# A change to a kernel

A Trainium2 kernel in raw Bass. Each change is traced through the code before it is run; then its result is given, and at the end why.

## The inputs

From the reference program:

~~~python
kernel_name = 'mk_xattn_ffn_d1_seqx_r8_cc98d9'
~~~

The reference program's inputs, by name, type and shape:

~~~text
x: float32 [64, 64, 256]
ctx_512: float32 [64, 64, 64]
L0_xattn_Wq: float32 [256, 256]
L0_xattn_Wkv_expand: float32 [512, 64]
L0_xattn_Wout: float32 [256, 256]
L0_ffn_router_w: float32 [64, 256]
L0_ffn_gate_up_proj: float32 [64, 128, 256]
L0_ffn_down_proj: float32 [64, 256, 64]
L0_ffn_shared_gate_w: float32 [64, 256]
L0_ffn_shared_up_w: float32 [64, 256]
L0_ffn_shared_down_w: float32 [256, 64]
L0_ffn_shared_expert_gate_w: float32 [1, 256]
~~~

## The kernel

This version passes the check below. Parts that the changes do not touch are left out, as marked.

~~~python
from contextlib import ExitStack
import concourse.bass as bass
from concourse import mybir
F32 = mybir.dt.float32
BF16 = mybir.dt.bfloat16
I32 = mybir.dt.int32
U32 = mybir.dt.uint32
ALU = mybir.AluOpType
ACT = mybir.ActivationFunctionType
AX = mybir.AxisListType
P = 128
SEQ = 64
D = 256
KC = D // P
L = 64
NH, HD = 16, 16
HP = NH // 2
TOKENS = 64 * SEQ
NB = TOKENS // P
E, I, TOPK = 64, 64, 8
LN_EPS = 1e-5
SCORE_SCALE = HD ** -0.5
PVW = 2 * HD + 2
W8 = I + 1 + I + E
ROW = D + 2
HB = NB // 2
REGION = HB + 1
SPARE = E * REGION
TH = -(-(HB * TOPK + E - 1) // 8) * 8
TILES = 2 * TH
PAIRS = TILES // 2
NP = 4
NS = 8
PAD_FROM, PADS = HB + 6, 8
NOWHERE = 1 << 20
LN_EXP_SET = 6
MASKED = -1e30
REMOVED = -3e38
C_IDENT, C_UPPER, C_CAUSAL, C_EXPERT, C_REGION = 0, P, 2 * P, 2 * P + 4 * SEQ, 2 * P + 4 * SEQ + E
C_WIDTH = C_REGION + E
def build(nc, x, ctxT, wq, wk, wv, wo, w8, sd, wgu, wd, consts, out):
    xf = x.rearrange("b s d -> (b s) d")
    of = out.rearrange("b s d -> (b s) d")
    dispatch = [nc.dram_tensor(f"dispatch{h}", [(SPARE + 1) * P, ROW], F32, kind="Internal").ap() for h in range(2)]
    results = nc.dram_tensor("results", [TOKENS * TOPK, D], F32, kind="Internal").ap()
    with ExitStack() as es:
        def sb(name, shape, dt=F32):
            return es.enter_context(nc.sbuf_tensor(name, shape, dt))
        def sem(name):
            return es.enter_context(nc.semaphore(name))
        ps = es.enter_context(nc.psum_tensor("ps", [P, 8, 512], F32))
        X = sb("X", [P, NB, D])
        WGU = sb("WGU", [P, E, KC, 2 * I])
        WD = sb("WD", [P, E, D])
        H2 = sb("H2", [P, 2 * TOPK * ROW])
        WQ = sb("WQ", [P, KC, D])
        WO = sb("WO", [P, KC, D])
        WE = sb("WE", [P, KC, W8])
        xh = sb("xh", [P, D])
        xhT = sb("xhT", [P, KC, P])
        qT = sb("qT", [P, KC, P])
        kM = sb("kM", [P, 2 * KC, P])
        VBD = sb("VBD", [P, 2, HP, PVW])
        SM = sb("SM", [P, 4, 4, SEQ])
        PT = sb("PT", [P, HP, P])
        attn = sb("attn", [P, HP, 2, HD])
        attnT = sb("attnT", [P, KC, P])
        h2T = sb("h2T", [P, KC, P])
        ident = sb("ident", [P, P])
# ... lines 70 to 78 left out
        msum = sb("msum", [P, E], BF16)
        msum0 = sb("msum0", [P, E], BF16)
        small = sb("small", [P, 408])
        up = WD[L:P].rearrange("p e d -> p (e d)")
        WK = up[:, 0:512].rearrange("p (a m) -> p a m", a=2 * KC)
        WV = up[:, 512:768].rearrange("p (a m) -> p a m", a=2)
        CTX = up[:, 768:1024].rearrange("p (s t) -> p s t", s=2)
        SD = up[:, 1024:1280]
        hsT = up[:, 1280:1408]
        at = [0]
        def cut(n):
            at[0] += n
            return small[:, at[0] - n:at[0]]
        st1, st2 = cut(6), cut(6)
        mv1 = cut(4).rearrange("p (s c) -> p s c", s=2)
        mv2 = cut(2)
        ln1, ln2, rstd1, rstd2, eps = cut(1), cut(1), cut(2), cut(1), cut(1)
        mx, rden = cut(NH), cut(NH)
        top, dtop, ew, idxf, posf = cut(8), cut(8), cut(8), cut(8), cut(8)
        wsum, rsum = cut(1), cut(1)
        idx = cut(8).bitcast(U32)
        posi_ = cut(2 * TOPK).bitcast(I32)
        posi = posi_.rearrange("p (s k) -> p s k", s=2)
        result_at = posi_.rearrange("p (s t) -> p s t", t=2)
        eg, hs = cut(I + 1), cut(I)
        pose, rep = cut(E), cut(E)
        h2x = H2[:, :].rearrange("p (s k c) -> p s k c", s=2, k=TOPK)
        stage = SM[:, :, :, :].rearrange("p a b c -> p (a b c)")
        xt = H2[:, 0:NP * 2 * ROW].rearrange("p (s t c) -> p s t c", s=NP, t=2)
        eo = H2[:, NP * 2 * ROW:NP * 2 * (ROW + D)].rearrange("p (s t c) -> p s t c", s=NP, t=2)
        xTs = PT[:, :, :].rearrange("p (s t k) r -> p s t k r", s=2, t=2)
        smf = SM[:, :, :, :].rearrange("p a b c -> p (a b c)")
        gate = smf[:, 0:4 * I].rearrange("p (s t c) -> p s t c", s=2, t=2)
        hid = smf[:, 4 * I:8 * I].rearrange("p (s t c) -> p s t c", s=2, t=2)
        hTs = smf[0:I, 8 * I:8 * I + 4 * P].rearrange("p (s t r) -> p s t r", s=2, t=2)
# ... lines 114 to 122 left out
            "p (h t) -> p h t", h=2)
        etab = WE[0:1, :, :].rearrange("p a b -> p (a b)")[:, 0:TILES].bitcast(I32)
        rtab = WO[0:1, :, :].rearrange("p a b -> p (a b)")[:, 0:TILES].bitcast(I32)
        res = WGU[:, :, :, :].rearrange("p e k m -> p (e k m)").rearrange("p (s k d) -> p s k d", s=NS, k=TOPK)
        S_ps = ps[:, 0:4, 0:256].rearrange("p r (a t) -> p r a t", a=4)
        k_ps = ps[:, 0, :].rearrange("p (a t) -> p a t", a=2 * KC)
        wo_ps = ps[:, 1, 0:D]
# ... lines 130 to 145 left out
        x_in = [sem("x_in0"), sem("x_in1")]
        ctx_in = [sem("ctx_in0"), sem("ctx_in1")]
        zeroed = sem("zeroed")
        SETUP = 11
        setup = sem("setup")
        places_made = sem("places_made")
        (stats1_done, var1_ready, ln1_done, rstd1_ready, xh_ready, xhT_made, xhT_ready, k_made, k_ready, v_made,
         v_ready, q_made, q_ready, s_made, mx_ready, sm_ready, p_ready, pt_made, pt_ready, pv_made, rden_ready,
         an_ready, attnT_made, attnT_ready, wo_made, x1_ready, stats2_done, var2_ready, ln2_done, rstd2_ready,
         h2_ready, h2c_ready, h2T_made, h2T_ready, g8_made, top_ready, rep_ready, dtop_ready, mask_ready, idx_ready,
         idxf_ready, ew_ready, rsum_ready, w_ready, eg_ready, egp_ready, egr_ready, hsg_ready, hs_ready, pre_made,
         hsT_made, hsT_ready, sd_made, resid_ready, pose_ready, posf_ready, pos_ready, msum_ready, place_ready) = (
            sem(n) for n in (
                "stats1_done var1_ready ln1_done rstd1_ready xh_ready xhT_made xhT_ready k_made k_ready v_made "
                "v_ready q_made q_ready s_made mx_ready sm_ready p_ready pt_made pt_ready pv_made rden_ready "
                "an_ready attnT_made attnT_ready wo_made x1_ready stats2_done var2_ready ln2_done rstd2_ready "
                "h2_ready h2c_ready h2T_made h2T_ready g8_made top_ready rep_ready dtop_ready mask_ready idx_ready "
                "idxf_ready ew_ready rsum_ready w_ready eg_ready egp_ready egr_ready hsg_ready hs_ready pre_made "
                "hsT_made hsT_ready sd_made resid_ready pose_ready posf_ready pos_ready msum_ready place_ready").split())
        dispatched = [sem("dispatched0"), sem("dispatched1")]
        counts_made, tab_step, tab_ready, ends_made, rows_made, tileno_ready = (
# ... lines 167 to 169 left out
            sem(n) for n in "halved half_counts padrow_ready padding_ready".split())
        xt_in = [sem(f"xt_in{s}") for s in range(NP)]
        scattered = [sem(f"scattered{s}") for s in range(NP)]
        result_at_ready = sem("result_at_ready")
        xT_made, xT_ready, gu_made, gate_ready, hid_ready, hT_made, hT_ready, eo_made, eo_ready = (
            sem(n) for n in "xT_made xT_ready gu_made gate_ready hid_ready hT_made hT_ready eo_made eo_ready".split())
        res_in = [sem(f"res_in{s}") for s in range(NS)]
        red_done, out_ready = sem("red_done"), sem("out_ready")
        out_in = [sem("out_in0"), sem("out_in1")]
        block = es.enter_context(nc.Block())
        def steps(eng, step, second=None):
            for i in range(3):
                step(i, i % 2)
# ... lines 183 to 194 left out
        passed = {}
        def apart(eng):
            if eng not in passed:
                passed[eng] = sem(f"passed{len(passed)}")
            eng.sem_inc(passed[eng], 1)
        def early(i, n):
            return isinstance(i, int) and i < n
        def there(i):
            return not isinstance(i, int) or 0 <= i < NB
        def pair_steps(eng, step):
            for m in range(4):
                step(m, m)
            with eng.Fori(4, PAIRS - (4 - 1), 4) as m:
                for u in range(4):
                    step(m + u, u)
            for m in range(PAIRS, PAIRS + 3):
                step(m, m % 4)
        def pair_there(m):
            return not isinstance(m, int) or 0 <= m < PAIRS
        def block_count(i, s):
            return (i - s) * 8 + 16
        def dispatched_count(i, s):
            return (i - s) * (8 * TOPK)
        def slot_count(m, s):
            return (m - s) * (32 // NP) + 32
        @block.sync
        def _(sp):
# ... lines 222 to 232 left out
            def load(i, s):
                load_x(i + 2, s)
                load_context(i, s)
# ... lines 236 to 247 left out
            EPB = E // 8
# ... lines 249 to 275 left out
            rows_of = [sp.alloc_register(f"rows{t}") for t in range(2)]
            def load_pair(h, m, s):
                if not early(m, NP):
                    sp.wait_ge(hid_ready, m - (NP - 1))
                    sp.wait_ge(result_at_ready, m - (NP - 1))
                sp.reg_load(rows_of, rtab[0:1, bass.ds(m * 2, 2)])
                for t in range(2):
                    r = sp.snap(rows_of[t], min_val=0, max_val=SPARE)
                    sp.dma_start(xt[:, s, t, :], tiles_of[h][r]).then_inc(xt_in[s], 16)
            sp.wait_ge(pads_in[0], 16 * E)
            sp.wait_ge(spare_in, 32)
            for s in range(2):
                sp.wait_ge(dispatched[s], NB // 2 * 16 * TOPK)
            sp.wait_ge(padrow_ready, 2)
            sp.wait_ge(tab_ready, 1)
# ... lines 291 to 297 left out
                for s in range(NP):
                    load_pair(0, m + s, s)
            sp.wait_ge(pads_in[1], 16 * E)
            with sp.Fori(PAIRS // 2, PAIRS - (NP - 1), NP) as m:
                for s in range(NP):
                    load_pair(1, m + s, s)
            for s in range(NP):
                sp.wait_ge(scattered[s], 32 * (PAIRS // NP))
            sp.wait_ge(gu_made, PAIRS)
            res_of = results.rearrange("(n p k) d -> n p k d", p=P, k=TOPK)
            for s in range(NS):
                sp.dma_start(res[:, s, :, :], res_of[s]).then_inc(res_in[s], 16)
            with sp.Fori(NS, NB - (NS - 1), NS) as i:
                for s in range(NS):
                    sp.wait_ge(red_done, i + (s + 1 - NS))
                    sp.dma_start(res[:, s, :, :], res_of[i + s]).then_inc(res_in[s], 16)
        @block.tensor
        def _(pe):
            pe.wait_ge(setup, SETUP)
            pe.wait_ge(weights_in, 16 * 6)
            def transpose_xh(i):
# ... lines 319 to 324 left out
            def project_k(i, s):
                if there(i):
                    pe.wait_ge(ctx_in[s], block_count(i, s))
                    for a in range(2 * KC):
                        t = pe.matmul(k_ps[:, a, :], WK[:, a, :], CTX[:, s, :], start=True, stop=True)
                    t.then_inc(k_made, 1)
# ... lines 331 to 339 left out
            def project_q(i):
                if there(i):
                    pe.wait_ge(xhT_ready, i + 1)
                    for c in range(KC):
                        for kc in range(KC):
                            t = pe.matmul(q_ps[:, c, :], WQ[:, kc, c * P:(c + 1) * P], xhT[:, kc, :],
                                          start=(kc == 0), stop=(kc == KC - 1))
                    t.then_inc(q_made, 1)
# ... lines 348 to 367 left out
            def transpose_p(i):
                if there(i):
                    pe.wait_ge(p_ready, i + 1)
                    for h in range(2):
                        if h == 0:
                            pe.wait_ge(attnT_ready, i)
                        elif not (isinstance(i, int) and i < 2):
                            pe.wait_ge(hs_ready, i - 1)
                            pe.wait_ge(idx_ready, i - 1)
                        for j in range(4):
                            r, c = (4 * h + j) // 2, j % 2
                            t = pe.transpose(PT_ps[h][:, j, :], SM[:, r, 2 * c:2 * c + 2, :], ident[:, :])
                        t.then_inc(pt_made, 1)
# ... lines 381 to 391 left out
            def transpose_attn(i):
                if there(i):
                    pe.wait_ge(an_ready, i + 1)
                    for c in range(KC):
                        t = pe.transpose(aT_ps[:, c, :], attn[:, 4 * c:4 * c + 4, :, :], ident[:, :])
                    t.then_inc(attnT_made, 1)
            def project_out(i):
                if there(i):
                    pe.wait_ge(attnT_ready, i + 1)
                    pe.wait_ge(sm_ready, min(i + 2, NB) if isinstance(i, int) else i + 2)
                    for kc in range(KC):
                        t = pe.matmul(wo_ps, attnT[:, kc, :], WO[:, kc, :], start=(kc == 0), stop=(kc == KC - 1))
                    t.then_inc(wo_made, 1)
# ... lines 405 to 417 left out
            def prefix(i):
                if there(i):
                    pe.wait_ge(resid_ready, i)
                    if isinstance(i, int) and i == HB:
                        pe.wait_ge(halved, 2)
                        pe.matmul(cnt_ps, onesb[:, 0:1], msum0[:, :], start=True, stop=True).then_inc(half_counts, 1)
                    pe.wait_ge(mask_ready, i + 1)
                    pe.wait_ge(msum_ready, i)
                    pe.matmul(pre_ps, upperb[:, :], maskb[:, :], start=True, stop=False)
                    pe.matmul(pre_ps, onesb[:, :], msum[:, :], start=False, stop=True).then_inc(pre_made, 1)
                    pe.wait_ge(hs_ready, i + 1)
                    pe.wait_ge(xhT_ready, min(i + 4, NB) if isinstance(i, int) else i + 4)
                    apart(pe)
                    pe.transpose(hsT_ps, hs, ident[:, :]).then_inc(hsT_made, 1)
            def shared_down(i):
                if there(i):
                    pe.wait_ge(hsT_ready, i + 1)
                    pe.wait_ge(pose_ready, i + 1)
                    pe.matmul(sd_ps, hsT, SD, start=True, stop=True).then_inc(sd_made, 1)
            def step(i, s):
                transpose_xh(i)
                project_k(i, s)
                transpose_attn(i - 2)
                prefix(i - 3)
                project_q(i)
                project_out(i - 2)
                transpose_p(i - 1)
                scores(i)
                shared_down(i - 3)
                transpose_h2(i - 2, s)
                times_v(i - 1)
                project_v(i, s)
                shared_and_router(i - 2)
            steps(pe, step)
            pe.wait_ge(msum_ready, NB)
            pe.wait_ge(resid_ready, NB)
            pe.matmul(ps[0:E, 0, 0:1], msum0[:, :], onesb[:, 0:1], start=True, stop=True)
# ... lines 455 to 466 left out
            experts = [[pe.alloc_register(f"expert{g}_{k}") for k in range(4)] for g in range(2)]
            def load_experts(m, u):
                if pair_there(m) and u % 2 == 0:
                    pe.reg_load(experts[u // 2], etab[0:1, bass.ds(m * 2, 4)])
            def expert(u, t):
                return pe.snap(experts[u // 2][u % 2 * 2 + t], min_val=0, max_val=E - 1)
            def transpose_rows(m, u):
                if pair_there(m):
                    pe.wait_ge(xt_in[u], slot_count(m, u))
                    if not early(m, 2):
                        pe.wait_ge(xT_ready, m - 1)
                    for t in range(2):
                        for c in range(KC):
                            n = pe.transpose(ps[:, u % 2, (t * KC + c) * P:(t * KC + c + 1) * P],
                                             xt[:, u, t, c * P:(c + 1) * P], ident[:, :])
                    n.then_inc(xT_made, 1)
            def gate_up(m, u):
                if pair_there(m):
                    pe.wait_ge(xT_ready, m + 1)
                    if not early(m, 2):
                        pe.wait_ge(hid_ready, m - 1)
                    for t in range(2):
                        e = expert(u, t)
                        for kc in range(KC):
                            n = pe.matmul(ps[:, 2 + u % 2, t * 2 * I:(t + 1) * 2 * I], xTs[:, u % 2, t, kc, :],
                                          WGU[:, e, kc, :], start=(kc == 0), stop=(kc == KC - 1))
                    n.then_inc(gu_made, 1)
            def transpose_hidden(m, u):
                if pair_there(m):
                    pe.wait_ge(hid_ready, m + 1)
                    if not early(m, 2):
                        pe.wait_ge(hT_ready, m - 1)
                    apart(pe)
                    for t in range(2):
                        n = pe.transpose(ps[0:I, 4 + u % 2, t * P:(t + 1) * P], hid[:, u % 2, t, :], ident[:, :])
                    n.then_inc(hT_made, 1)
            def down(m, u):
                if pair_there(m):
                    pe.wait_ge(hT_ready, m + 1)
                    if not early(m, 2):
                        pe.wait_ge(eo_ready, m - 1)
                    for t in range(2):
                        n = pe.matmul(ps[:, 6 + u % 2, t * D:(t + 1) * D], hTs[:, u % 2, t, :],
                                      WD[0:I, expert(u, t), :], start=True, stop=True)
                    n.then_inc(eo_made, 1)
            def pair_step(m, u):
                transpose_rows(m, u)
                load_experts(m - 1, (u + 3) % 4)
                gate_up(m - 1, (u + 3) % 4)
                transpose_hidden(m - 2, (u + 2) % 4)
                down(m - 3, (u + 1) % 4)
            pair_steps(pe, pair_step)
        @block.scalar
        def _(act):
            act.add_instruction(mybir.InstLoadActFuncSet(name=nc.get_next_instruction_name(), engine=mybir.EngineType.Activation,
                                                         ins=[], outs=[], act_func_set_id=LN_EXP_SET))
            act.wait_ge(setup, SETUP)
            def gates(i):
                if there(i):
                    act.wait_ge(g8_made, i + 1)
                    act.wait_ge(hs_ready, i)
                    act.activation(eg, g8_ps[:, 0:I + 1], ACT.Exp, scale=-1.0).then_inc(eg_ready, 1)
            def copy_xhT(i):
                if there(i):
                    act.wait_ge(xhT_made, i + 1)
                    act.wait_ge(q_made, i)
                    act.copy(xhT[:, :, :], xT_ps).then_inc(xhT_ready, 1)
            def copy_k(i):
                if there(i):
                    act.wait_ge(k_made, i + 1)
                    act.wait_ge(s_made, i)
                    act.copy(kM[:, :, :], k_ps).then_inc(k_ready, 1)
            def copy_v(i):
                if there(i):
# ... lines 541 to 602 left out
            def step(i, s):
                gates(i - 3)
                copy_xhT(i)
                copy_v(i - 1)
                copy_k(i)
                choice_weights(i - 3)
                copy_attnT(i - 2)
                copy_hsT(i - 3)
                copy_q(i)
                copy_p(i - 1)
                rstd_2(i - 2)
                rstd_1(i + 2, s)
                copy_h2T(i - 2)
                repeat_h2(i - 2, s)
                exponentials(i)
            rstd_1(0, 0)
            rstd_1(1, 1)
            steps(act, step)
            def gate_silu(m, u):
                if pair_there(m):
                    act.wait_ge(gu_made, m + 1)
                    if not early(m, 2):
                        act.wait_ge(hid_ready, m - 1)
                    gu = ps[:, 2 + u % 2, 0:4 * I].rearrange("p (t c) -> p t c", t=2)
                    act.activation(gate[:, u % 2, :, :], gu[:, :, 0:I], ACT.Silu).then_inc(gate_ready, 1)
            def copy_result(m, u):
                if pair_there(m):
                    act.wait_ge(eo_made, m + 1)
                    if not early(m, NP):
                        act.wait_ge(scattered[u], slot_count(m, u) - 32)
                    act.copy(eo[:, u, :, :], ps[:, 6 + u % 2, 0:2 * D].rearrange("p (t c) -> p t c", t=2)).then_inc(
                        eo_ready, 1)
            def pair_step(m, u):
                gate_silu(m - 1, (u + 3) % 4)
                copy_result(m - 3, (u + 1) % 4)
            pair_steps(act, pair_step)
            out_of = of.rearrange("(n p) d -> n p d", p=P)
            with act.Fori(0, NB - (2 - 1), 2) as i:
                for s in range(2):
                    act.wait_ge(out_ready, i + (s + 1))
                    act.dma_start(out_of[i + s], X[:, i + s, :]).then_inc(out_in[s], 16)
            for s in range(2):
                act.wait_ge(out_in[s], 16 * (NB // 2))
        @block.gpsimd
        def _(pool):
            pool.iota(places[:, :], [[1, TOPK]], base=0, channel_multiplier=TOPK).then_inc(places_made, 1)
            pool.wait_ge(setup, SETUP)
            def scatter_rows(i, s, h):
                if there(i):
                    pool.wait_ge(dispatched[s], dispatched_count(i, s))
                    pool.wait_ge(places_made, i + 1)
                    apart(pool)
                    pool.tensor_copy(h2x[:, s, :, D + 1].bitcast(I32), places[:, :]).then_inc(place_ready, 1)
                    pool.wait_ge(place_ready, i + 1)
                    apart(pool)
                    pool.tensor_scalar(places[:, :], places[:, :], float(P * TOPK), None, ALU.add).then_inc(places_made, 1)
                    pool.wait_ge(h2c_ready, i + 1)
                    pool.wait_ge(w_ready, i + 1)
                    pool.wait_ge(pos_ready, i + 1)
                    apart(pool)
                    for k in range(TOPK):
                        pool.indirect_dma_start(dispatch[h], bass.IndirectOffsetOnAxis(posi[:, s, k:k + 1], 0),
                                                h2x[:, s, k, :], None).then_inc(dispatched[s], 16)
            def step_of(h):
                def step(i, s):
                    scatter_rows(i - 3, 1 - s, h)
                return step
            pool.wait_ge(places_made, 1)
            first, second = step_of(0), step_of(1)
            steps(pool, first, second)
            pool.wait_ge(q_made, NB)
            pool.iota(tilei, [[1, TH]], base=0, channel_multiplier=0).then_inc(tileno_ready, 1)
            def copy_places(m, u):
                if pair_there(m):
                    pool.wait_ge(xt_in[u % NP], slot_count(m, u % NP))
                    if not early(m, 2 * NP):
                        pool.wait_ge(scattered[u % NP], slot_count(m, u % NP) - 64)
                    apart(pool)
                    pool.tensor_copy(result_at[:, u, :], xt[:, u % NP, :, D + 1].bitcast(I32)).then_inc(result_at_ready, 1)
            def scatter_results(m, u):
                if pair_there(m):
                    pool.wait_ge(result_at_ready, m + 1)
                    pool.wait_ge(eo_ready, m + 1)
                    apart(pool)
                    for t in range(2):
                        pool.indirect_dma_start(results, bass.IndirectOffsetOnAxis(result_at[:, u, t:t + 1], 0),
                                                eo[:, u % NP, t, :], None, bounds_check=TOKENS * TOPK - 1,
                                                oob_is_err=False).then_inc(scattered[u % NP], 16)
            def pair_step(m, u):
                copy_places(m, u)
                scatter_results(m - 3, (u + 5) % 8)
            for m in range(8):
                pair_step(m, m)
            with pool.Fori(8, PAIRS - (8 - 1), 8) as m:
                for u in range(8):
                    pair_step(m + u, u)
            for m in range(PAIRS, PAIRS + 3):
                pair_step(m, m % 8)
        @block.vector
        def _(dve):
            dve.memset(padding[:, 0:D + 1], 0.0).then_inc(padding_ready, 1)
            dve.memset(padding[:, D + 1:D + 2].bitcast(I32), NOWHERE).then_inc(padding_ready, 1)
            dve.memset(VBD[:, :, :, :], 0.0).then_inc(zeroed, 1)
            dve.memset(eps, LN_EPS).then_inc(setup, 1)
            dve.memset(onesb[:, :], 1.0).then_inc(setup, 1)
            dve.memset(msum[:, :], 0.0).then_inc(setup, 1)
            dve.wait_ge(zeroed, 1)
            dve.memset(VBD[0:SEQ, :, :, 2 * HD:2 * HD + 1], 1.0).then_inc(setup, 1)
            dve.memset(VBD[SEQ:P, :, :, 2 * HD + 1:PVW], 1.0).then_inc(setup, 1)
            dve.wait_ge(consts_in, 16)
            dve.tensor_copy(ident[:, :], stage[:, C_IDENT:C_IDENT + P]).then_inc(setup, 1)
            dve.tensor_copy(identb[:, :], stage[:, C_IDENT:C_IDENT + P]).then_inc(setup, 1)
            dve.tensor_copy(upperb[:, :], stage[:, C_UPPER:C_UPPER + P]).then_inc(setup, 1)
            dve.tensor_copy(causalb[:, :], stage[:, C_CAUSAL:C_CAUSAL + 4 * SEQ]).then_inc(setup, 1)
            dve.tensor_copy(expertno[:, :], stage[:, C_EXPERT:C_EXPERT + E]).then_inc(setup, 1)
            dve.tensor_copy(regionrow[:, :], stage[:, C_REGION:C_REGION + E]).then_inc(setup, 1)
# ... lines 719 to 754 left out
            def route(i):
                if there(i):
# ... lines 757 to 761 left out
                    dve.match_replace(rep, top, lg_ps, REMOVED).then_inc(rep_ready, 1)
                    dve.tensor_scalar(dtop, top, top[:, 0:1], None, ALU.subtract).then_inc(dtop_ready, 1)
                    dve.wait_ge(rep_ready, i + 1)
                    dve.wait_ge(pre_made, i)
                    dve.tensor_tensor(maskb[:, :], rep, lg_ps, ALU.not_equal).then_inc(mask_ready, 1)
                    dve.max_index(idx, top, lg_ps).then_inc(idx_ready, 1)
                    dve.wait_ge(idx_ready, i + 1)
                    dve.tensor_copy(idxf, idx).then_inc(idxf_ready, 1)
            def shared_hidden(i):
                if there(i):
                    dve.wait_ge(eg_ready, i + 1)
                    dve.tensor_scalar(eg, eg, 1.0, None, ALU.add).then_inc(egp_ready, 1)
                    dve.wait_ge(egp_ready, i + 1)
                    dve.reciprocal(eg, eg).then_inc(egr_ready, 1)
                    dve.wait_ge(egr_ready, i + 1)
                    dve.wait_ge(hsT_made, i)
                    dve.scalar_tensor_tensor(hs, eg[:, 0:I], eg[:, I:I + 1], g_ps, ALU.mult,
                                             ALU.mult).then_inc(hsg_ready, 1)
                    dve.wait_ge(hsg_ready, i + 1)
                    dve.tensor_tensor(hs, hs, u_ps, ALU.mult).then_inc(hs_ready, 1)
            def add_attention(i):
                if there(i):
                    dve.wait_ge(wo_made, i + 1)
                    dve.tensor_tensor(X[:, i, :], X[:, i, :], wo_ps, ALU.add).then_inc(x1_ready, 1)
                    dve.wait_ge(x1_ready, i + 1)
                    apart(dve)
# ... lines 788 to 829 left out
            def step(i, s):
                route(i - 3)
                shared_hidden(i - 3)
                weigh(i - 3, 1 - s)
                place(i - 3, 1 - s)
                add_attention(i - 2)
                stats_1(i + 2, s)
                normalise_2(i - 2, s)
                normalise_1(i + 1, 1 - s)
                row_max(i)
                add_shared(i - 3)
                divide(i - 1)
# ... lines 842 to 870 left out
            def copy_rowsT(m, u):
                if pair_there(m):
                    dve.wait_ge(xT_made, m + 1)
                    if not early(m, 2):
                        dve.wait_ge(gu_made, m - 1)
                    dve.tensor_copy(xTs[:, u % 2, :, :, :],
                                    ps[:, u % 2, :].rearrange("p (t k r) -> p t k r", t=2, k=KC)).then_inc(xT_ready, 1)
            def copy_hiddenT(m, u):
                if pair_there(m):
                    dve.wait_ge(hT_made, m + 1)
                    if not early(m, 2):
                        dve.wait_ge(eo_made, m - 1)
                    dve.tensor_copy(hTs[:, u % 2, :, :],
                                    ps[0:I, 4 + u % 2, 0:2 * P].rearrange("p (t r) -> p t r", t=2)).then_inc(hT_ready, 1)
            def hidden(m, u):
                if pair_there(m):
                    dve.wait_ge(gate_ready, m + 1)
                    if not early(m, 2):
                        dve.wait_ge(hT_made, m - 1)
                    for t in range(2):
                        n = dve.scalar_tensor_tensor(hid[:, u % 2, t, :], gate[:, u % 2, t, :], xt[:, u, t, D:D + 1],
                                                     ps[:, 2 + u % 2, (2 * t + 1) * I:(2 * t + 2) * I], ALU.mult,
                                                     ALU.mult)
                    n.then_inc(hid_ready, 1)
            def pair_step(m, u):
                copy_rowsT(m, u)
                hidden(m - 1, (u + 3) % 4)
                copy_hiddenT(m - 2, (u + 2) % 4)
            pair_steps(dve, pair_step)
            total = PT[:, 0:4, :].rearrange("p (s a) b -> p s (a b)", s=2)
            with dve.Fori(0, NB - (NS - 1), NS) as i:
                for s in range(NS):
                    dve.wait_ge(res_in[s], i * 2 + 16)
                    dve.wait_ge(out_ready, i + max(s - 1, 0))
                    dve.tensor_reduce(total[:, s % 2, :], res[:, s, :, :].rearrange("p k d -> p d k"), AX.X,
                                      ALU.add).then_inc(red_done, 1)
                    dve.wait_ge(red_done, i + (s + 1))
                    dve.tensor_tensor(X[:, i + s, :], X[:, i + s, :], total[:, s % 2, :],
                                      ALU.add).then_inc(out_ready, 1)
_OUTS = [((64, 64, 256), 'float32')]
def kernel(**inputs):
# ... lines 912 to 928 left out
    consts[:, C_CAUSAL:C_CAUSAL + 4 * SEQ] = np.tile(np.triu(np.full((SEQ, SEQ), MASKED), 1), (2, 4))
# ... lines 930 to 946 left out
    args = [nc.dram_tensor(n, v.shape, _mybir.dt.from_np(v.dtype), kind="ExternalInput").ap()
            for n, v in arrays.items()]
    for i, (shape, dtype) in enumerate(_OUTS):
        args.append(nc.dram_tensor(f"out_{i}_dram", shape, _mybir.dt.from_np(np.dtype(dtype)), kind="ExternalOutput").ap())
# ... lines 951 to 954 left out
~~~

## The check

Each version is built for the chip and then run in the instruction-level simulator with its race detector on. The run must end, and the outputs must be finite and agree with the reference within bounds. A version can fail by a data race, a semaphore race, a deadlock, NaN or inf, wrong values, a read of memory that it has not written, or a refusal by the build. The simulator fills memory that was never written with NaN and refuses most reads of bytes that still belong to an earlier tile.

## Change 1, to the kernel above

~~~diff
--- before.py
+++ after.py
@@ -30,6 +30,9 @@
 TILES = 2 * TH
 PAIRS = TILES // 2
 NP = 4
+RES_FROM = PAIRS // 2 + 8
+SUM_FROM = RES_FROM + 8
+SUM_TO = SUM_FROM + 4 * HB
 NS = 8
 PAD_FROM, PADS = HB + 6, 8
 NOWHERE = 1 << 20
@@ -56,14 +59,9 @@
         WQ = sb("WQ", [P, KC, D])
         WO = sb("WO", [P, KC, D])
         WE = sb("WE", [P, KC, W8])
-        xh = sb("xh", [P, D])
-        xhT = sb("xhT", [P, KC, P])
-        qT = sb("qT", [P, KC, P])
-        kM = sb("kM", [P, 2 * KC, P])
-        VBD = sb("VBD", [P, 2, HP, PVW])
+        wide = sb("wide", [P, 4 * D + 2 * KC * P + 2 * HP * PVW])
         SM = sb("SM", [P, 4, 4, SEQ])
         PT = sb("PT", [P, HP, P])
-        attn = sb("attn", [P, HP, 2, HD])
         attnT = sb("attnT", [P, KC, P])
         h2T = sb("h2T", [P, KC, P])
         ident = sb("ident", [P, P])
@@ -79,6 +77,16 @@
         msum = sb("msum", [P, E], BF16)
         msum0 = sb("msum0", [P, E], BF16)
         small = sb("small", [P, 408])
+        used = [0]
+        def operand(n):
+            used[0] += n
+            return wide[:, used[0] - n:used[0]]
+        xh = operand(D)
+        xhT = operand(D).rearrange("p (c t) -> p c t", c=KC)
+        qT = operand(D).rearrange("p (c t) -> p c t", c=KC)
+        attn = operand(D).rearrange("p (h a d) -> p h a d", h=HP, a=2)
+        kM = operand(2 * KC * P).rearrange("p (a t) -> p a t", a=2 * KC)
+        VBD = operand(2 * HP * PVW).rearrange("p (b h c) -> p b h c", b=2, h=HP)
         up = WD[L:P].rearrange("p e d -> p (e d)")
         WK = up[:, 0:512].rearrange("p (a m) -> p a m", a=2 * KC)
         WV = up[:, 512:768].rearrange("p (a m) -> p a m", a=2)
@@ -92,7 +100,7 @@
         st1, st2 = cut(6), cut(6)
         mv1 = cut(4).rearrange("p (s c) -> p s c", s=2)
         mv2 = cut(2)
-        ln1, ln2, rstd1, rstd2, eps = cut(1), cut(1), cut(2), cut(1), cut(1)
+        ln1, ln2, rstd1, rstd2, eps, one = cut(1), cut(1), cut(2), cut(1), cut(1), cut(1)
         mx, rden = cut(NH), cut(NH)
         top, dtop, ew, idxf, posf = cut(8), cut(8), cut(8), cut(8), cut(8)
         wsum, rsum = cut(1), cut(1)
@@ -100,6 +108,7 @@
         posi_ = cut(2 * TOPK).bitcast(I32)
         posi = posi_.rearrange("p (s k) -> p s k", s=2)
         result_at = posi_.rearrange("p (s t) -> p s t", t=2)
+        row_weight = cut(2 * TOPK).rearrange("p (s t) -> p s t", t=2)
         eg, hs = cut(I + 1), cut(I)
         pose, rep = cut(E), cut(E)
         h2x = H2[:, :].rearrange("p (s k c) -> p s k c", s=2, k=TOPK)
@@ -123,6 +132,8 @@
             "p (h t) -> p h t", h=2)
         etab = WE[0:1, :, :].rearrange("p a b -> p (a b)")[:, 0:TILES].bitcast(I32)
         rtab = WO[0:1, :, :].rearrange("p a b -> p (a b)")[:, 0:TILES].bitcast(I32)
+        res0 = wide[:, 0:TOPK * D].rearrange("p (k d) -> p k d", k=TOPK)
+        totals = [attnT[:, :, :].rearrange("p a b -> p (a b)"), h2T[:, :, :].rearrange("p a b -> p (a b)")]
         res = WGU[:, :, :, :].rearrange("p e k m -> p (e k m)").rearrange("p (s k d) -> p s k d", s=NS, k=TOPK)
         S_ps = ps[:, 0:4, 0:256].rearrange("p r (a t) -> p r a t", a=4)
         k_ps = ps[:, 0, :].rearrange("p (a t) -> p a t", a=2 * KC)
@@ -146,21 +157,21 @@
         x_in = [sem("x_in0"), sem("x_in1")]
         ctx_in = [sem("ctx_in0"), sem("ctx_in1")]
         zeroed = sem("zeroed")
-        SETUP = 11
+        SETUP = 12
         setup = sem("setup")
         places_made = sem("places_made")
         (stats1_done, var1_ready, ln1_done, rstd1_ready, xh_ready, xhT_made, xhT_ready, k_made, k_ready, v_made,
          v_ready, q_made, q_ready, s_made, mx_ready, sm_ready, p_ready, pt_made, pt_ready, pv_made, rden_ready,
          an_ready, attnT_made, attnT_ready, wo_made, x1_ready, stats2_done, var2_ready, ln2_done, rstd2_ready,
          h2_ready, h2c_ready, h2T_made, h2T_ready, g8_made, top_ready, rep_ready, dtop_ready, mask_ready, idx_ready,
-         idxf_ready, ew_ready, rsum_ready, w_ready, eg_ready, egp_ready, egr_ready, hsg_ready, hs_ready, pre_made,
+         idxf_ready, ew_ready, rsum_ready, w_ready, eg_ready, egl_ready, egs_ready, hsg_ready, hs_ready, pre_made,
          hsT_made, hsT_ready, sd_made, resid_ready, pose_ready, posf_ready, pos_ready, msum_ready, place_ready) = (
             sem(n) for n in (
                 "stats1_done var1_ready ln1_done rstd1_ready xh_ready xhT_made xhT_ready k_made k_ready v_made "
                 "v_ready q_made q_ready s_made mx_ready sm_ready p_ready pt_made pt_ready pv_made rden_ready "
                 "an_ready attnT_made attnT_ready wo_made x1_ready stats2_done var2_ready ln2_done rstd2_ready "
                 "h2_ready h2c_ready h2T_made h2T_ready g8_made top_ready rep_ready dtop_ready mask_ready idx_ready "
-                "idxf_ready ew_ready rsum_ready w_ready eg_ready egp_ready egr_ready hsg_ready hs_ready pre_made "
+                "idxf_ready ew_ready rsum_ready w_ready eg_ready egl_ready egs_ready hsg_ready hs_ready pre_made "
                 "hsT_made hsT_ready sd_made resid_ready pose_ready posf_ready pos_ready msum_ready place_ready").split())
         dispatched = [sem("dispatched0"), sem("dispatched1")]
         counts_made, tab_step, tab_ready, ends_made, rows_made, tileno_ready = (
@@ -170,10 +181,11 @@
             sem(n) for n in "halved half_counts padrow_ready padding_ready".split())
         xt_in = [sem(f"xt_in{s}") for s in range(NP)]
         scattered = [sem(f"scattered{s}") for s in range(NP)]
-        result_at_ready = sem("result_at_ready")
-        xT_made, xT_ready, gu_made, gate_ready, hid_ready, hT_made, hT_ready, eo_made, eo_ready = (
-            sem(n) for n in "xT_made xT_ready gu_made gate_ready hid_ready hT_made hT_ready eo_made eo_ready".split())
+        xT_made, xT_ready, tags_ready, gu_made, gate_ready, hid_ready, hT_made, hT_ready, eo_made, eo_ready = (
+            sem(n) for n in
+            "xT_made xT_ready tags_ready gu_made gate_ready hid_ready hT_made hT_ready eo_made eo_ready".split())
         res_in = [sem(f"res_in{s}") for s in range(NS)]
+        res0_in, quarter_done, quarter_added = sem("res0_in"), sem("quarter_done"), sem("quarter_added")
         red_done, out_ready = sem("red_done"), sem("out_ready")
         out_in = [sem("out_in0"), sem("out_in1")]
         block = es.enter_context(nc.Block())
@@ -201,14 +213,23 @@
             return isinstance(i, int) and i < n
         def there(i):
             return not isinstance(i, int) or 0 <= i < NB
-        def pair_steps(eng, step):
-            for m in range(4):
+        def pair_steps(eng, step, beside=None):
+            def eights(first, last, also):
+                with eng.Fori(first, last - (8 - 1), 8) as m:
+                    for u in range(8):
+                        step(m + u, u)
+                        if also:
+                            also(m, u)
+            for m in range(8):
                 step(m, m)
-            with eng.Fori(4, PAIRS - (4 - 1), 4) as m:
-                for u in range(4):
-                    step(m + u, u)
+            if beside:
+                eights(8, SUM_FROM, None)
+                eights(SUM_FROM, SUM_TO, beside)
+                eights(SUM_TO, PAIRS, None)
+            else:
+                eights(8, PAIRS, None)
             for m in range(PAIRS, PAIRS + 3):
-                step(m, m % 4)
+                step(m, m % 8)
         def pair_there(m):
             return not isinstance(m, int) or 0 <= m < PAIRS
         def block_count(i, s):
@@ -276,8 +297,8 @@
             rows_of = [sp.alloc_register(f"rows{t}") for t in range(2)]
             def load_pair(h, m, s):
                 if not early(m, NP):
-                    sp.wait_ge(hid_ready, m - (NP - 1))
-                    sp.wait_ge(result_at_ready, m - (NP - 1))
+                    sp.wait_ge(xT_made, m - (NP - 1))
+                    sp.wait_ge(tags_ready, m - (NP - 1))
                 sp.reg_load(rows_of, rtab[0:1, bass.ds(m * 2, 2)])
                 for t in range(2):
                     r = sp.snap(rows_of[t], min_val=0, max_val=SPARE)
@@ -298,18 +319,30 @@
                 for s in range(NP):
                     load_pair(0, m + s, s)
             sp.wait_ge(pads_in[1], 16 * E)
-            with sp.Fori(PAIRS // 2, PAIRS - (NP - 1), NP) as m:
+            res_of = results.rearrange("(n p k) d -> n p k d", p=P, k=TOPK)
+            def pairs(m):
                 for s in range(NP):
                     load_pair(1, m + s, s)
+            with sp.Fori(PAIRS // 2, RES_FROM - (NP - 1), NP) as m:
+                pairs(m)
+            for s in range(NP):
+                sp.wait_ge(scattered[s], 32 * (PAIRS // 2 // NP))
+            pairs(RES_FROM)
+            sp.dma_start(res0, res_of[0]).then_inc(res0_in, 16)
+            with sp.Fori(RES_FROM + NP, RES_FROM + NP * HB - (NP - 1), NP) as m:
+                pairs(m)
+                sp.wait_ge(quarter_done, m - RES_FROM)
+                sp.dma_start(res0, res_of[sp.snap((m - RES_FROM) // NP)]).then_inc(res0_in, 16)
+            with sp.Fori(RES_FROM + NP * HB, PAIRS - (NP - 1), NP) as m:
+                pairs(m)
             for s in range(NP):
                 sp.wait_ge(scattered[s], 32 * (PAIRS // NP))
             sp.wait_ge(gu_made, PAIRS)
-            res_of = results.rearrange("(n p k) d -> n p k d", p=P, k=TOPK)
             for s in range(NS):
-                sp.dma_start(res[:, s, :, :], res_of[s]).then_inc(res_in[s], 16)
-            with sp.Fori(NS, NB - (NS - 1), NS) as i:
+                sp.dma_start(res[:, s, :, :], res_of[HB + s]).then_inc(res_in[s], 16)
+            with sp.Fori(HB + NS, NB - (NS - 1), NS) as i:
                 for s in range(NS):
-                    sp.wait_ge(red_done, i + (s + 1 - NS))
+                    sp.wait_ge(red_done, i + (s + 1 - NS - HB))
                     sp.dma_start(res[:, s, :, :], res_of[i + s]).then_inc(res_in[s], 16)
         @block.tensor
         def _(pe):
@@ -439,8 +472,8 @@
                 project_k(i, s)
                 transpose_attn(i - 2)
                 prefix(i - 3)
+                project_out(i - 2)
                 project_q(i)
-                project_out(i - 2)
                 transpose_p(i - 1)
                 scores(i)
                 shared_down(i - 3)
@@ -467,18 +500,18 @@
             experts = [[pe.alloc_register(f"expert{g}_{k}") for k in range(4)] for g in range(2)]
             def load_experts(m, u):
                 if pair_there(m) and u % 2 == 0:
-                    pe.reg_load(experts[u // 2], etab[0:1, bass.ds(m * 2, 4)])
+                    pe.reg_load(experts[u // 2 % 2], etab[0:1, bass.ds(m * 2, 4)])
             def expert(u, t):
-                return pe.snap(experts[u // 2][u % 2 * 2 + t], min_val=0, max_val=E - 1)
+                return pe.snap(experts[u // 2 % 2][u % 2 * 2 + t], min_val=0, max_val=E - 1)
             def transpose_rows(m, u):
                 if pair_there(m):
-                    pe.wait_ge(xt_in[u], slot_count(m, u))
+                    pe.wait_ge(xt_in[u % NP], slot_count(m, u % NP))
                     if not early(m, 2):
                         pe.wait_ge(xT_ready, m - 1)
                     for t in range(2):
                         for c in range(KC):
                             n = pe.transpose(ps[:, u % 2, (t * KC + c) * P:(t * KC + c + 1) * P],
-                                             xt[:, u, t, c * P:(c + 1) * P], ident[:, :])
+                                             xt[:, u % NP, t, c * P:(c + 1) * P], ident[:, :])
                     n.then_inc(xT_made, 1)
             def gate_up(m, u):
                 if pair_there(m):
@@ -511,10 +544,10 @@
                     n.then_inc(eo_made, 1)
             def pair_step(m, u):
                 transpose_rows(m, u)
-                load_experts(m - 1, (u + 3) % 4)
-                gate_up(m - 1, (u + 3) % 4)
-                transpose_hidden(m - 2, (u + 2) % 4)
-                down(m - 3, (u + 1) % 4)
+                load_experts(m - 1, (u + 7) % 8)
+                gate_up(m - 1, (u + 7) % 8)
+                transpose_hidden(m - 2, (u + 6) % 8)
+                down(m - 3, (u + 5) % 8)
             pair_steps(pe, pair_step)
         @block.scalar
         def _(act):
@@ -526,6 +559,10 @@
                     act.wait_ge(g8_made, i + 1)
                     act.wait_ge(hs_ready, i)
                     act.activation(eg, g8_ps[:, 0:I + 1], ACT.Exp, scale=-1.0).then_inc(eg_ready, 1)
+                    act.wait_ge(eg_ready, i + 1)
+                    act.activation(eg, eg, ACT.Ln, bias=one).then_inc(egl_ready, 1)
+                    act.wait_ge(egl_ready, i + 1)
+                    act.activation(eg, eg, ACT.Exp, scale=-1.0).then_inc(egs_ready, 1)
             def copy_xhT(i):
                 if there(i):
                     act.wait_ge(xhT_made, i + 1)
@@ -625,16 +662,27 @@
                         act.wait_ge(hid_ready, m - 1)
                     gu = ps[:, 2 + u % 2, 0:4 * I].rearrange("p (t c) -> p t c", t=2)
                     act.activation(gate[:, u % 2, :, :], gu[:, :, 0:I], ACT.Silu).then_inc(gate_ready, 1)
-            def copy_result(m, u):
+            def copy_hiddenT(m, u):
+                if pair_there(m):
+                    act.wait_ge(hT_made, m + 1)
+                    if not early(m, 2):
+                        act.wait_ge(eo_made, m - 1)
+                    act.copy(hTs[:, u % 2, :, :],
+                             ps[0:I, 4 + u % 2, 0:2 * P].rearrange("p (t r) -> p t r", t=2)).then_inc(hT_ready, 1)
+            def weigh_result(m, u):
                 if pair_there(m):
                     act.wait_ge(eo_made, m + 1)
+                    act.wait_ge(tags_ready, m + 1)
                     if not early(m, NP):
-                        act.wait_ge(scattered[u], slot_count(m, u) - 32)
-                    act.copy(eo[:, u, :, :], ps[:, 6 + u % 2, 0:2 * D].rearrange("p (t c) -> p t c", t=2)).then_inc(
-                        eo_ready, 1)
+                        act.wait_ge(scattered[u % NP], slot_count(m, u % NP) - 32)
+                    for t in range(2):
+                        n = act.activation(eo[:, u % NP, t, :], ps[:, 6 + u % 2, t * D:(t + 1) * D], ACT.Copy,
+                                           scale=row_weight[:, u, t:t + 1])
+                    n.then_inc(eo_ready, 1)
             def pair_step(m, u):
-                gate_silu(m - 1, (u + 3) % 4)
-                copy_result(m - 3, (u + 1) % 4)
+                gate_silu(m - 1, (u + 7) % 8)
+                copy_hiddenT(m - 2, (u + 6) % 8)
+                weigh_result(m - 3, (u + 5) % 8)
             pair_steps(act, pair_step)
             out_of = of.rearrange("(n p) d -> n p d", p=P)
             with act.Fori(0, NB - (2 - 1), 2) as i:
@@ -672,16 +720,9 @@
             steps(pool, first, second)
             pool.wait_ge(q_made, NB)
             pool.iota(tilei, [[1, TH]], base=0, channel_multiplier=0).then_inc(tileno_ready, 1)
-            def copy_places(m, u):
-                if pair_there(m):
-                    pool.wait_ge(xt_in[u % NP], slot_count(m, u % NP))
-                    if not early(m, 2 * NP):
-                        pool.wait_ge(scattered[u % NP], slot_count(m, u % NP) - 64)
-                    apart(pool)
-                    pool.tensor_copy(result_at[:, u, :], xt[:, u % NP, :, D + 1].bitcast(I32)).then_inc(result_at_ready, 1)
             def scatter_results(m, u):
                 if pair_there(m):
-                    pool.wait_ge(result_at_ready, m + 1)
+                    pool.wait_ge(tags_ready, m + 1)
                     pool.wait_ge(eo_ready, m + 1)
                     apart(pool)
                     for t in range(2):
@@ -689,21 +730,15 @@
                                                 eo[:, u % NP, t, :], None, bounds_check=TOKENS * TOPK - 1,
                                                 oob_is_err=False).then_inc(scattered[u % NP], 16)
             def pair_step(m, u):
-                copy_places(m, u)
                 scatter_results(m - 3, (u + 5) % 8)
-            for m in range(8):
-                pair_step(m, m)
-            with pool.Fori(8, PAIRS - (8 - 1), 8) as m:
-                for u in range(8):
-                    pair_step(m + u, u)
-            for m in range(PAIRS, PAIRS + 3):
-                pair_step(m, m % 8)
+            pair_steps(pool, pair_step)
         @block.vector
         def _(dve):
             dve.memset(padding[:, 0:D + 1], 0.0).then_inc(padding_ready, 1)
             dve.memset(padding[:, D + 1:D + 2].bitcast(I32), NOWHERE).then_inc(padding_ready, 1)
             dve.memset(VBD[:, :, :, :], 0.0).then_inc(zeroed, 1)
             dve.memset(eps, LN_EPS).then_inc(setup, 1)
+            dve.memset(one, 1.0).then_inc(setup, 1)
             dve.memset(onesb[:, :], 1.0).then_inc(setup, 1)
             dve.memset(msum[:, :], 0.0).then_inc(setup, 1)
             dve.wait_ge(zeroed, 1)
@@ -769,11 +804,7 @@
                     dve.tensor_copy(idxf, idx).then_inc(idxf_ready, 1)
             def shared_hidden(i):
                 if there(i):
-                    dve.wait_ge(eg_ready, i + 1)
-                    dve.tensor_scalar(eg, eg, 1.0, None, ALU.add).then_inc(egp_ready, 1)
-                    dve.wait_ge(egp_ready, i + 1)
-                    dve.reciprocal(eg, eg).then_inc(egr_ready, 1)
-                    dve.wait_ge(egr_ready, i + 1)
+                    dve.wait_ge(egs_ready, i + 1)
                     dve.wait_ge(hsT_made, i)
                     dve.scalar_tensor_tensor(hs, eg[:, 0:I], eg[:, I:I + 1], g_ps, ALU.mult,
                                              ALU.mult).then_inc(hsg_ready, 1)
@@ -875,37 +906,46 @@
                         dve.wait_ge(gu_made, m - 1)
                     dve.tensor_copy(xTs[:, u % 2, :, :, :],
                                     ps[:, u % 2, :].rearrange("p (t k r) -> p t k r", t=2, k=KC)).then_inc(xT_ready, 1)
-            def copy_hiddenT(m, u):
-                if pair_there(m):
-                    dve.wait_ge(hT_made, m + 1)
-                    if not early(m, 2):
-                        dve.wait_ge(eo_made, m - 1)
-                    dve.tensor_copy(hTs[:, u % 2, :, :],
-                                    ps[0:I, 4 + u % 2, 0:2 * P].rearrange("p (t r) -> p t r", t=2)).then_inc(hT_ready, 1)
+            def copy_tags(m, u):
+                if pair_there(m):
+                    dve.wait_ge(xt_in[u % NP], slot_count(m, u % NP))
+                    if not early(m, 2 * NP):
+                        dve.wait_ge(scattered[u % NP], slot_count(m, u % NP) - 64)
+                    apart(dve)
+                    dve.tensor_copy(row_weight[:, u, :], xt[:, u % NP, :, D])
+                    dve.tensor_copy(result_at[:, u, :], xt[:, u % NP, :, D + 1].bitcast(I32)).then_inc(tags_ready, 1)
             def hidden(m, u):
                 if pair_there(m):
                     dve.wait_ge(gate_ready, m + 1)
                     if not early(m, 2):
                         dve.wait_ge(hT_made, m - 1)
-                    for t in range(2):
-                        n = dve.scalar_tensor_tensor(hid[:, u % 2, t, :], gate[:, u % 2, t, :], xt[:, u, t, D:D + 1],
-                                                     ps[:, 2 + u % 2, (2 * t + 1) * I:(2 * t + 2) * I], ALU.mult,
-                                                     ALU.mult)
-                    n.then_inc(hid_ready, 1)
+                    gu = ps[:, 2 + u % 2, 0:4 * I].rearrange("p (t c) -> p t c", t=2)
+                    dve.tensor_tensor(hid[:, u % 2, :, :], gate[:, u % 2, :, :], gu[:, :, I:2 * I],
+                                      ALU.mult).then_inc(hid_ready, 1)
             def pair_step(m, u):
                 copy_rowsT(m, u)
-                hidden(m - 1, (u + 3) % 4)
-                copy_hiddenT(m - 2, (u + 2) % 4)
-            pair_steps(dve, pair_step)
-            total = PT[:, 0:4, :].rearrange("p (s a) b -> p s (a b)", s=2)
-            with dve.Fori(0, NB - (NS - 1), NS) as i:
+                copy_tags(m, u)
+                hidden(m - 1, (u + 7) % 8)
+            def sum_quarter(m, u):
+                b = dve.snap((m - SUM_FROM) // 4) + u // 4
+                cols = slice(u % 4 * (D // 4), (u % 4 + 1) * (D // 4))
+                if u % 4 == 0:
+                    dve.wait_ge(res0_in, (m - SUM_FROM) * 4 + (u // 4 + 1) * 16)
+                apart(dve)
+                dve.tensor_reduce(totals[0][:, cols], res0[:, :, cols].rearrange("p k d -> p d k"), AX.X,
+                                  ALU.add).then_inc(quarter_done, 1)
+                dve.wait_ge(quarter_done, m + (u + 1 - SUM_FROM))
+                t = dve.tensor_tensor(X[:, b, cols], X[:, b, cols], totals[0][:, cols], ALU.add)
+                t.then_inc(out_ready if u % 4 == 3 else quarter_added, 1)
+            pair_steps(dve, pair_step, sum_quarter)
+            with dve.Fori(HB, NB - (NS - 1), NS) as i:
                 for s in range(NS):
-                    dve.wait_ge(res_in[s], i * 2 + 16)
+                    dve.wait_ge(res_in[s], (i - HB) * 2 + 16)
                     dve.wait_ge(out_ready, i + max(s - 1, 0))
-                    dve.tensor_reduce(total[:, s % 2, :], res[:, s, :, :].rearrange("p k d -> p d k"), AX.X,
+                    dve.tensor_reduce(totals[s % 2], res[:, s, :, :].rearrange("p k d -> p d k"), AX.X,
                                       ALU.add).then_inc(red_done, 1)
-                    dve.wait_ge(red_done, i + (s + 1))
-                    dve.tensor_tensor(X[:, i + s, :], X[:, i + s, :], total[:, s % 2, :],
+                    dve.wait_ge(red_done, i + (s + 1 - HB))
+                    dve.tensor_tensor(X[:, i + s, :], X[:, i + s, :], totals[s % 2],
                                       ALU.add).then_inc(out_ready, 1)
 _OUTS = [((64, 64, 256), 'float32')]
 def kernel(**inputs):
~~~

### Trace

1. The hunks, in order.
 - Constants RES_FROM, SUM_FROM, SUM_TO.
 - `wide` replaces six tensors; `operand()` cuts them.
 - `small` gains `one` and `row_weight`.
 - `res0` aliases `wide`; `totals` aliases attnT and h2T.
 - SETUP becomes 12; semaphores egl_ready, egs_ready, tags_ready, res0_in, quarter_done, quarter_added appear; result_at_ready, egp_ready, egr_ready go.
 - `pair_steps` unrolls by 8 and takes `beside`.
 - SP `load_pair` waits on xT_made and tags_ready; half 0 results are loaded to `res0` among the pair loads, half 1 afterwards.
 - PE: project_out before project_q; indices modulo 8.
 - ACT: sigmoid through Ln/Exp, copy_hiddenT, weigh_result.
 - Pool: copy_places removed.
 - DVE: copy_tags, a plain product in hidden, sum_quarter, final loop over blocks 16 to 31.

2. Constants. HB*TOPK+E-1 = 191, so TH = 192, TILES = 384, PAIRS = 192. RES_FROM = 96+8 = 104, SUM_FROM = 112, SUM_TO = 112+64 = 176. The DVE loops cover 8..111, 112..175 and 176..191, all whole eights.

3. Does `wide` hold its users? Operands: 4·256 + 512 + 544 = 2080 floats, the sum of the six old tensors. `res0` takes 2048 of them. The printed cuts of `small` total 396 of 408; whether omitted lines 114 to 122 cut more cannot be seen.

4. Setup count: eps, one, onesb, msum, two VBD memsets and six copies make 12, equal to SETUP. `one` is written before ACT passes `act.wait_ge(setup, SETUP)`.

5. Sigmoid. eg = exp(-g), then Ln(eg+1), then exp(-that), which is 1/(1+exp(-g)). Each in-place step waits on the previous (`eg_ready`, `egl_ready`), and DVE waits `egs_ready, i + 1`. The next overwrite waits `hs_ready, i`, after the last eg read. Values agree.

6. project_out moved ahead of project_q. For i=2, project_out(0) no longer follows the wait xhT_ready ≥ 3. It waits attnT_ready ≥ 1, raised by copy_attnT(0), which ACT issues after copy_xhT(2) and copy_k(2). The Trainium skill states that ScalarE is strict FIFO, so those copies come first. It also waits sm_ready ≥ 2. The definition of q_ps is left out; moving project_q later removes none of its own waits.

7. Tags. Pair m writes row_weight and result_at slot m%8. At m=8 the wait is scattered[0] ≥ 96-64 = 32, pair 0's two scatters. Can pair 4's scatter fill that count? weigh_result(4) waits scattered[0] ≥ 32 before eo is written, and the scatter of pair 4 waits for eo_ready, so no. ACT and Pool both wait `tags_ready, m + 1`. The first tensor_copy has no increment, but the second follows it on DVE's FIFO.

8. xt reuse. Load of pair 4 waits xT_made ≥ 1 and tags_ready ≥ 1: both readers of pair 0 are past. `hidden` no longer reads xt, so dropping the hid_ready wait is sound.

9. ACT's pair step m: gate_silu(m-1), copy_hiddenT(m-2), weigh_result(m-3). PE's step m produces gu, hT, eo in the same order. hTs reuse waits eo_made ≥ m-1, PSUM bank reuse waits hT_ready ≥ m-1. No cycle here.

10. SP's result loading, first trips. `Fori(PAIRS // 2, RES_FROM - (NP - 1), NP)` is Fori(96, 101, 4): pairs 96..103. Then scattered[s] ≥ 32·24 = 768, which is pairs 0..95; these can finish, since nothing in them needs later loads. Then `pairs(RES_FROM)` loads 104..107, and block 0 goes to `res0`.

11. Next, `Fori(RES_FROM + NP, ...)` starts with m = 108. Its body is `pairs(m)`, loading 108..111, then `sp.wait_ge(quarter_done, m - RES_FROM)`, which is quarter_done ≥ 4. Only after that come the block 1 DMA and the trip m = 112, which loads pairs 112..115.

12. Who raises quarter_done? Only `sum_quarter`, through `beside`, called in `eights(SUM_FROM, SUM_TO, beside)`. Its first trip has m = 112, u = 0, and `step(m + u, u)` runs before `also(m, u)`. So quarter_done is 0 until DVE finishes step(112, 0), and it reaches 4 only after step 115.

13. What does step(112, 0) need? `copy_rowsT` waits `xT_made, m + 1` = 113. PE's transpose_rows(112) waits `xt_in[0]` ≥ slot_count(112, 0) = 112·8+32 = 928, that is 29 loads into slot 0 at 32 each. `copy_tags` waits for the same 928. Loads so far into slot 0 are pairs 0, 4, ..., 108: 28 loads, 896.

14. Could pair 112 be loaded elsewhere? Loads of xt exist only in SP's `load_pair`, and SP sits in trip m = 108 at quarter_done ≥ 4. Could a quarter run earlier? Before 112 the DVE loop is `eights(8, SUM_FROM, None)`, with no `beside`. So SP waits for DVE's quarters, DVE waits for PE's transpose of pair 112, PE waits for SP's load. The cycle closes on every schedule; no timing avoids it.

15. The remaining counts. res0_in: at m=112, u=0 it is 16, at u=4 it is 32, at m=120, u=0 it is 48, matching one 16 per block. SP's last wait would be m=164, quarter_done ≥ 60, with 64 made in all. The totals are consistent, but the position of the waits is eight pairs too early against the sums: block 0's quarters belong to pairs 112..115, yet the wait for them stands before the load of 112.

16. The tail. res for blocks 16..31 waits `res_in[s], (i - HB) * 2 + 16`: 16 at i=16, 32 at i=24. red_done ≥ i+(s+1-NS-HB) at i=24, s=0 is 1, right. out_ready reaches 16 from the quarters, as i=16 wants.

17. Before the stop, is there an earlier failure? `res0` is written after pairs 0..95 were scattered, long after the attention operands in `wide` were read. Half 1 scatters hit result rows of blocks 16..31 while `res0` reads block 0, so the rows are disjoint. Nothing printed fails before the stall. The forecast is that pairs up to 111 get through and the run then stops, with SP on quarter_done, PE on xt_in[0] and DVE on xT_made: a deadlock, certain by the printed lines.

Verdict before the run: it deadlocks (chance of passing: 3 in 100).

### Result

The version deadlocked.

~~~text
DeadlockException: Deadlock detected!
simulate(): machine quiescent with 5 timeline(s) still parked — deadlock:
  Core 0: PE waits for SP, SP waits for DVE, DVE waits for PE.
  The program has branches, so an instruction said to be still to come may never run.
  Core 0: PE is stuck at I-3168 (RegisterAlu, just before kernel.py:513): xt_in0 (Sem184) is 896 and must be >= 928. SP I-1010 (DMACopy, kernel.py:305) adds 16 on each pass of its loop, and SP is stuck in that loop at I-7604; 3 more instructions would add to it.
  Core 0: SP is stuck at I-7604 (FusedRegOps, just before kernel.py:335): quarter_done (Sem211) is 0 and must be >= 4. DVE I-7003 (TensorReduce, kernel.py:935) would add 1, but comes 11 instructions after I-6976, where DVE is stuck; 7 more instructions would add to it.
  Core 0: DVE is stuck at I-6976 (RegisterAlu, just before kernel.py:907): xT_made (Sem192) is 112 and must be >= 113. PE I-3173 (Matmult, kernel.py:513) adds 1 on each pass of its loop, and PE is stuck in that loop at I-3168; 7 more instructions would add to it.
  Core 0: ACT is stuck at I-4707 (RegisterAlu, just before kernel.py:664): gu_made (Sem195) is 111 and must be >= 112. PE I-3209 (Matmult, kernel.py:524) adds 1 on each pass of its loop, and PE is stuck in that loop at I-3168; 8 more instructions would add to it.
  Core 0: PL is stuck at I-5465 (EventSemaphore, just before kernel.py:729): eo_ready (Sem201) is 109 and must be >= 110. ACT I-4725 (Activation, kernel.py:679) adds 1 on each pass of its loop, and ACT is stuck in that loop at I-4707; 10 more instructions would add to it.
~~~

## Trying a fix

Steps 11 to 14 found this fault: SP's quarter_done 0 against 4 stands before pair 112's load, xt_in0 stays 896 against 928 on PE, and xT_made 112 against 113 on DVE. SP must load through pair 115 before that wait, so RES_FROM moves to 108 while SUM_FROM stays 112.

~~~diff
--- before.py
+++ after.py
@@ -31,6 +31,6 @@
 PAIRS = TILES // 2
 NP = 4
-RES_FROM = PAIRS // 2 + 8
-SUM_FROM = RES_FROM + 8
+RES_FROM = PAIRS // 2 + 12
+SUM_FROM = RES_FROM + 4
 SUM_TO = SUM_FROM + 4 * HB
 NS = 8
~~~

At m = 112 SP loads pairs 112 to 115, then waits for quarter_done 4, which DVE reaches at step 115. Each later trip keeps this offset; the last is m = 168 with count 60 after loading pair 171. The loops stay whole: 96 to 104, 112 to 168, 172 to 188, and SUM_TO remains 176. The new risk is what the stall hid: the quarter sums, the reuse of totals and the tail have not yet run. Chance of passing: 84 in 100.

The patched version passed the check.

The run confirms that the loads and quarter sums complete, and that the tail over blocks 16 to 31 gives passing values; the patched version was not run on a chip. The patch cures the cycle and keeps the wait that guards `res0`. It gives up four pairs of lead: block 0's load now follows pair 111's load instead of pair 107's. The alternative, an earlier `SUM_FROM` such as 104, would have to stay a multiple of eight, since the loops of `pair_steps` go by eights.

## Why change 1 failed

The deciding rule comes from the code: a wait is met only if its increments do not depend on what the waiting engine issues later. Before the change, SP issued every pair load before its first result load. Its `red_done` waits then asked only for sums of results that it had already loaded. The same three waits would hang a chip (not run).

The trace in hindsight. The forecast of a deadlock was right, and steps 11 to 14 decided it.

Step 15 is false in "eight pairs too early": at m = 108 the loads reach pair 111, and the fourth quarter comes beside pair 115, so the gap is four pairs. The patched version closes exactly that gap.

Step 17 is false in "pairs up to 111 get through": `xT_made` 112 shows only the transposes of pairs 0 to 111. `gu_made` stood at 111 and `eo_ready` at 109, so expert outputs existed only for pairs 0 to 108.

Step 17's disjoint result rows rest partly on the left-out `steps`, and step 3 left the room in `small` open. The build reached simulation, so space was enough. The stalled run never reached the tail of step 16; the patched version ran it and passed.

To carry over. When a load loop gains a wait on work that another engine does beside later items, compute for the first trip the highest item already loaded and the item whose step raises the awaited count. If the second exceeds the first, and the missing loads come only after the wait, the loop deadlocks.
